# A change to a kernel

A Trainium2 kernel in raw Bass. Each change is traced through the code before it is run; then its result is given, and at the end why.

## The inputs

From the reference program:

~~~python
kernel_name = 'mk_conv_seq_d2_conv_nchw96_d1e003'
~~~

The reference program's inputs, by name, type and shape:

~~~text
x: float32 [16, 96, 64, 64]
L0_conv_fc1_w: float32 [96, 96]
L0_conv_fc1_b: float32 [96]
L0_conv_fc1_s: float32 [96]
L0_conv_fc1_t: float32 [96]
L0_conv_ew: float32 [192, 192]
L0_conv_eb: float32 [192]
L0_conv_es: float32 [192]
L0_conv_et: float32 [192]
L0_conv_fc2_w: float32 [96, 192]
L0_conv_fc2_b: float32 [96]
L0_conv_fc2_s: float32 [96]
L0_conv_fc2_t: float32 [96]
L1_conv_w1: float32 [576, 96]
L1_conv_g1: float32 [576]
L1_conv_b1: float32 [576]
L1_conv_m1: float32 [576]
L1_conv_v1: float32 [576]
L1_conv_wd: float32 [576, 1, 3, 3]
L1_conv_gd: float32 [576]
L1_conv_bd: float32 [576]
L1_conv_md: float32 [576]
L1_conv_vd: float32 [576]
L1_conv_w2: float32 [96, 576]
L1_conv_g2: float32 [96]
L1_conv_b2: float32 [96]
L1_conv_m2: float32 [96]
L1_conv_v2: float32 [96]
~~~

## The kernel

This version passes the check below. Parts that the changes do not touch are left out, as marked.

~~~python
import concourse.bass as bass
from concourse import mybir
from contextlib import ExitStack
B, C, H, W = 16, 96, 64, 64
WS = 8
NODES = WS * WS
O = 2 * C
KN = 8
HID = 576
FULL, HALF = HID // 128, HID % 128
PAIRS = (H // WS) * (W // WS) // 2
CHUNKS = H // WS
PPC = PAIRS // CHUNKS
CW = WS * W
STRIP = 16
STRIPS = H // STRIP
SLOTS = PAIRS // STRIPS
TAPS = 9
MISC = 3
PADW = W + 2
ONE128 = 128
NPAIRS, NSTRIPS = B * PAIRS, B * STRIPS
def valid(v, n):
    return not isinstance(v, int) or 0 <= v < n
FC1_AT = {5: (0, 7), 6: (1, 0), 13: (1, 1), 14: (1, 2), 21: (1, 3), 22: (1, 4), 29: (1, 5), 30: (1, 6)}
SSQ_AT = {2: (0, 5), 3: (0, 6), 6: (0, 7), 10: (1, 0), 18: (1, 1), 19: (1, 2), 22: (1, 3), 26: (1, 4)}
FC1_FIRST = {16: (1, 0), 17: (1, 1), 19: (1, 2), 20: (1, 3), 22: (1, 4), 29: (1, 5), 30: (1, 6)}
SSQ_FIRST = {17: (1, 0), 18: (1, 1), 20: (1, 2), 22: (1, 3), 26: (1, 4)}
NORMS_AT = 7
INV_AT = {8: 0}
ROWS_AT = 9
XN_AT = {11: 0, 12: 1, 13: 2, 14: 3}
# ... lines 33 to 36 left out
RELU2_AT = {6: [0], 7: [1], 10: [2], 11: [3, 4]}
W2_AT = {12: 0, 14: 1, 15: 2, 16: 3}
TAP_COUNTS = [5, 4, 5, 5, 5, 5, 6, 5]
ORDER = ('ssq', 'fc1', 'inv', 'fc2', 'w1', 'w2')
ADD_AT = {o + 1: q for o, q in W2_AT.items() if q % 2 == 1}
STORE_AT = {o + 2: q for o, q in W2_AT.items() if q % 2 == 1}
FIRST = [(g, k) for k in range(1, TAPS) for g in (0, 1)]
SECOND = [(g, k) for k in range(1, TAPS) for g in (2, 3, 4)]
TAP_AT = {2 + n: (FIRST + SECOND)[sum(TAP_COUNTS[:n]):sum(TAP_COUNTS[:n + 1])]
          for n in range(SLOTS)}
def w1_slot(gr, m):
    return next(o for o, parts in W1_AT.items() if (gr, m) in parts)
def due_in(table, b, p):
    found = []
    for o in sorted(table, reverse=True):
        if (p - o) % SLOTS == 0:
            k = (p - o) // SLOTS - 2
            if valid(STRIPS * b + k, NSTRIPS):
                found.append((o, k % STRIPS, STRIPS * b + k, table[o]))
    return found
def misc_jobs(b, p):
    jobs = []
    half = p // 16
    bi = b + half
# ... lines 61 to 63 left out
    for kind, table in (("ssq", SSQ_FIRST if first else SSQ_AT), ("fc1", FC1_FIRST if first else FC1_AT)):
# ... lines 65 to 67 left out
                jobs.append((kind, b + ahead, c))
    if q in INV_AT and valid(bi, B):
        jobs.append(("inv", bi, c0 + INV_AT[q]))
    if p % 4 == 1:
        bc, c = (b, (p - 5) // 4) if p >= 5 else (b - 1, CHUNKS - 1)
        if valid(bc, B):
            jobs.append(("fc2", bc, c))
# ... lines 75 to 78 left out
    jobs.sort(key=lambda job: ORDER.index(job[0]))
    return jobs
PART_STARTS = (0.25, 0.5, 0.75)
def part_of(jobs, part):
    return [k for k in range(len(jobs)) if sum(k >= f * len(jobs) for f in PART_STARTS) == part]
def jobs_in(b, upto=PAIRS):
    return sum(len(misc_jobs(b, p)) for p in range(16 if b < 0 else 0, upto))
PER_IMAGE = jobs_in(1)
BEFORE = {-1: 0, 0: jobs_in(-1)}
# ... lines 88 to 91 left out
def jobs_before(b):
    return BEFORE[b] if isinstance(b, int) else BEFORE[1] + (b - 1) * PER_IMAGE
def job_at(b, p, kind, which):
    n = 0
    for pp in range(16 if isinstance(b, int) and b < 0 else 0, PAIRS):
        for j in misc_jobs(b, pp):
            n += 1
            if pp == p and j[0] == kind and j[-1] == which:
                return jobs_before(b) + n
    raise AssertionError((b, p, kind, which))
def bank_of(b, p, k):
    if not isinstance(b, int):
        b = 1
    return (jobs_in(b, p) + k) % MISC
def bank_free(b, p, k):
    if not isinstance(b, int):
        b = 1
    i = jobs_in(b, p) + k
    if i >= MISC:
        return MISC
    backs = []
    for n in [] if b < 0 else [jobs_in(0), jobs_in(1)] if b == 1 else [jobs_in(b - 1)]:
        backs += [i + n - j for j in range(n) if j % MISC == i % MISC][-1:]
    return min(backs, default=i + 1)
def when(b, p, ago):
    p -= ago
    return (b, p) if p >= 0 else (b - 1, p + PAIRS)
def tap_number(s, g, k):
    k -= 1
    return s * 5 * (TAPS - 1) + (2 * k + g if g < 2 else 2 * (TAPS - 1) + 3 * k + g - 2) + 1
def due(count):
    return not isinstance(count, int) or count > 0
def build(nc, x, p97, p128, rows97, consts, consts128, consts16, out):
    f32, f16, u32 = mybir.dt.float32, mybir.dt.float16, mybir.dt.uint32
    ALU, ACT, AX = mybir.AluOpType, mybir.ActivationFunctionType, mybir.AxisListType
    ctx = ExitStack()
    with ctx:
        def sb(name, shape, dt=f32):
            return ctx.enter_context(nc.sbuf_tensor(name, shape, dt))
        def pb(name, shape):
            return ctx.enter_context(nc.psum_tensor(name, shape, f32))
        def sem(name):
            return ctx.enter_context(nc.semaphore(name))
        w97 = sb("w97", [C + 1, P97])
        w128 = sb("w128", [128, P128])
        cst = sb("cst", [128, CF])
        ones = sb("ones", [C, 1])
        eye128 = sb("eye128", [128, 128])
        c16 = sb("c16", [128, C16], f16)
        wVU = sb("wVU", [C + 1, 2, O])
        l0sc = sb("l0sc", [C, 2])
        bn = sb("bn", [128, 3, 5])
        sc1, sh1 = sb("sc1", [128, 5]), sb("sh1", [128, 5])
# ... lines 145 to 149 left out
        def col97(k):
            return w97[0:C, k:k + 1]
# ... lines 152 to 162 left out
        eye = cst[:, 81:81 + NODES]
        I2 = c16[:, 0:NODES]
        Imask = c16[:, 64:128]
        negI = c16[:, 192:256]
        LK = c16[:, 256:256 + KN * 128].rearrange("p (k m) -> p k m", k=KN)
# ... lines 168 to 172 left out
        ssq = sb("ssq", [128, 4 * PPC])
# ... lines 174 to 177 left out
        rows_dram = nc.dram_tensor("rows_dram", [2, 4 * CW], f32, kind="Internal").ap()
# ... lines 179 to 181 left out
        feat = sb("feat", [128, 2, 128], f16)
        featT = sb("featT", [128, 2, NODES], f16)
        VU = sb("VU", [128, 2, 2, O])
        MV = sb("MV", [128, 2, 2, (KN + 1) * NODES])
        g = sb("g", [128, 2, 3, NODES, KN + 1])
        gflat = g[:, 0].rearrange("p c n k -> p (c n k)")
        c16f = gflat[:, 0:C16]
        r97 = g[0:C + 1, 1].rearrange("p c n k -> p (c n k)")[:, 0:3 * O]
        hid = sb("hid", [128, 2, PPC, 3, NODES])
# ... lines 191 to 193 left out
        res = sb("res", [C, 2, CW])
        pmisc = [pb(f"pmisc{k}", [128, 512]) for k in range(MISC)]
        pscore = pb("pscore", [128, 512])
        pself = pb("pself", [128, 512])
        pvu = pb("pvu", [128, 512])
        pone = pvu[:, :].rearrange("p (k n) -> p k n", k=KN)
        pg = [pb(f"pg{k}", [128, 512]) for k in range(2)]
# ... lines 201 to 207 left out
        misc_ready, misc_evac = sem("misc_ready"), sem("misc_evac")
# ... lines 209 to 211 left out
        score_ready, top8_ready, idx_ready, a_ready, feat_ready = (sem(n) for n in (
            "score_ready", "top8_ready", "idx_ready", "a_ready", "feat_ready"))
        featT_ready, featT_evac, onehot_in, onehot_ready = (sem(n) for n in (
            "featT_ready", "featT_evac", "onehot_in", "onehot_ready"))
        vu_ready, vu_evac, gather_ready, self_ready, gelu_done, self_gelu = (sem(n) for n in (
            "vu_ready", "vu_evac", "gather_ready", "self_ready", "gelu_done", "self_gelu"))
        sp_passed, pool_passed, dve_passed = sem("sp_passed"), sem("pool_passed"), sem("dve_passed")
        hid_ready, tap0_done, tap_done, relu_done = (sem(n) for n in (
            "hid_ready", "tap0_done", "tap_done", "relu_done"))
        block = ctx.enter_context(nc.Block())
        def image_loop(eng, image, tail):
            image(-1, 16, PAIRS)
            image(0, 0, PAIRS)
            with eng.Fori(1, B - 2, 2) as b:
                image(b, 0, PAIRS)
                image(b + 1, 0, PAIRS)
            image(B - 1, 0, PAIRS)
            image(B, 0, tail)
        @block.sync
        def _(sp):
            xv = x.rearrange("b c row col -> b c (row col)")
            ov = out.rearrange("b c row col -> b c (row col)")
            def load_half(b, h):
                sp.dma_start(xin[:, h, :], xv[b, :, h * 4 * CW:(h + 1) * 4 * CW]).then_inc(xin_load[h], 16)
            sp.dma_start(w97[:, :], p97).then_inc(w97_load, 16)
            load_half(0, 0)
            sp.dma_start(w128[:, :], p128).then_inc(param_load, 16)
            sp.dma_start(r97[:, :], rows97).then_inc(param_load, 16)
            sp.dma_start(cst[:, :], consts).then_inc(param_load, 16)
            sp.dma_start(eye128[:, :], consts128).then_inc(param_load, 16)
            sp.dma_start(c16f[:, :], consts16).then_inc(param_load, 16)
            load_half(0, 1)
            def broadcast_norms(b, p, bi, h):
                n = 2 * bi + h
                fb, fp = when(b, p, ROWS_AT - 8)
                sp.wait_ge(misc_evac, job_at(fb, fp, "inv", 4 * h))
                sp.sem_inc(sp_passed, 1)
                sp.dma_start(rows_dram.rearrange("k (r n) -> (k r) n", n=128), norm_rows[:, :]).then_inc(rows_stored, 16)
                sp.wait_ge(rows_stored, 16 * (n + 1))
                sp.sem_inc(sp_passed, 1)
                if due(count := 4 * n):
                    sp.wait_ge(xn_ready, count)
                sp.sem_inc(sp_passed, 1)
                rows = invb[:, :, :].rearrange("p c n -> p (c n)")
                sp.dma_start(rows[0:C, :], rows_dram[0:1, :].to_broadcast([C, 4 * CW])).then_inc(rows_loaded, 16)
                sp.dma_start(rows[C:C + 1, :], rows_dram[1:2, :]).then_inc(rows_loaded, 16)
            def image(b, p0, p1):
                for p in range(p0, p1):
                    h = 1 if p < 16 else 0
                    if p % 16 == ROWS_AT and valid(b if h else b + 1, B):
                        broadcast_norms(b, p, b if h else b + 1, h)
                    if p in (1, 8) and valid(b, B) and valid(b + 1, B):
                        h = p // 8
                        if due(count := CHUNKS * b + 4 * h + 4):
                            sp.wait_ge(ysq_ready, count)
                        sp.sem_inc(sp_passed, 1)
                        load_half(b + 1, h)
                    for o, t, s, q in due_in(STORE_AT, b, p):
                        sp.wait_ge(out_sum[q // 2], 16 * (s + 1))
                        sp.sem_inc(sp_passed, 1)
                        c = 2 * t + q // 2
                        bs = b if p - o >= 2 * SLOTS else b - 1
                        sp.dma_start(ov[bs, :, c * CW:(c + 1) * CW], res[:, q // 2, :]).then_inc(
                            store_done[q // 2], 16)
            image_loop(sp, image, TAIL)
            for k in range(2):
                sp.wait_ge(store_done[k], 16 * NSTRIPS)
        @block.gpsimd
        def _(pool):
            pool.wait_ge(consts_ready, 2)
            xv = x.rearrange("b c row col -> b c (row col)")
            x1v = x1[:, :, :].rearrange("c row col -> c (row col)")
            def add_input(b, p, bc, c):
                pool.wait_ge(misc_evac, job_at(b, p, "fc2", c))
                pool.sem_inc(pool_passed, 1)
                nc.gpsimd.dma_start(x1v[:, c * CW:(c + 1) * CW], xv[bc, :, c * CW:(c + 1) * CW],
                                    accum_op=ALU.add).then_inc(x1_sum[c % 4], 16)
            def add_x1(b, p, o, t, s, q):
                fb, fp = when(b, p, 1)
                pool.wait_ge(misc_evac, job_at(fb, fp, "w2", q))
                pool.sem_inc(pool_passed, 1)
                c = 2 * t + q // 2
                nc.gpsimd.dma_start(res[:, q // 2, :], x1v[:, c * CW:(c + 1) * CW],
                                    accum_op=ALU.add).then_inc(out_sum[q // 2], 16)
            def inverse_norms(b, p, bi, h):
                n = 2 * bi + h
                fb, fp = when(b, p, 1)
                if due(count := job_at(fb, fp, "ssq", 4 * h + 3)):
                    pool.wait_ge(misc_evac, count)
                if due(count := 32 * n):
                    pool.wait_ge(rows_loaded, count)
                pool.sem_inc(pool_passed, 1)
                inv = norms[:, 0, :]
                nc.gpsimd.tensor_scalar(clamped[:, :], ssq[:, :], 1e-24, None, ALU.max).then_inc(pool_step, 1)
                pool.wait_ge(pool_step, 4 * n + 1)
                nc.gpsimd.tensor_tensor(inv, clamped[:, :], expo[:, 0:1].to_broadcast([128, 4 * PPC]),
                                        ALU.pow).then_inc(pool_step, 1)
                pool.wait_ge(pool_step, 4 * n + 2)
                nc.gpsimd.tensor_tensor(sqn[:, 0, :], ssq[:, :], inv, ALU.mult).then_inc(pool_step, 1)
                pool.wait_ge(pool_step, 4 * n + 3)
                nc.gpsimd.tensor_tensor(sqn[:, 1, :], sqn[:, 0, :], inv, ALU.mult).then_inc(pool_step, 1)
                pool.wait_ge(pool_step, 4 * n + 4)
                pool.sem_inc(pool_passed, 1)
                nc.gpsimd.tensor_scalar(norms[:, 1, :], sqn[:, 1, :], -0.5, None, ALU.mult).then_inc(inv_ready, 1)
            def stationary_copy(bi, c):
                pool.wait_ge(xn_ready, CHUNKS * bi + c + 1)
                if due(count := PPC * (CHUNKS * bi + c - 3)):
                    pool.wait_ge(score_ready, count)
                pool.sem_inc(pool_passed, 1)
                nc.gpsimd.tensor_copy(xs[0:C, c % 4, :], xn[0:C, c % 4, :]).then_inc(xs_ready, 1)
            def image(b, p0, p1):
                for p in range(p0, p1):
                    h = 1 if p < 16 else 0
                    bi = b if h else b + 1
                    if p % 16 == NORMS_AT and valid(bi, B):
                        inverse_norms(b, p, bi, h)
                    for o, t, s, q in due_in(ADD_AT, b, p):
                        add_x1(b, p, o, t, s, q)
                    if p % 16 in XN_AT and valid(bi, B):
                        stationary_copy(bi, 4 * h + XN_AT[p % 16])
                    if p % 4 == 1:
                        bc, c = (b, (p - 5) // 4) if p >= 5 else (b - 1, CHUNKS - 1)
                        if valid(bc, B):
                            add_input(b, p, bc, c)
            image_loop(pool, image, TAIL)
        @block.tensor
        def _(pe):
            def shared_job(b, p, k, job):
# ... lines 340 to 351 left out
                elif kind == "ssq":
                    bi, c = job[1:]
                    if due(count := CHUNKS * bi + c + 1):
                        pe.wait_ge(ysq_ready, count)
                    for j in range(PPC):
                        last = nc.tensor.matmul(ps[:, j:j + 1], ysq[:, c % 2, j * 128:(j + 1) * 128], ones[:, :],
                                                start=True, stop=True)
                elif kind == "inv":
                    bi, c = job[1:]
                    pe.wait_ge(inv_ready, 2 * bi + c // 4 + 1)
                    last = nc.tensor.matmul(ps[0:8 * PPC, 0:128], norms[:, :, :].rearrange("p k j -> p (k j)"),
                                            eye128[:, :], start=True, stop=True)
                elif kind == "fc2":
                    bc, c = job[1:]
                    if due(count := PAIRS * bc + PPC * (c + 1)):
                        pe.wait_ge(hid_ready, count)
                    hc = hid[:, c % 2]
                    pw = ps[0:C, :].rearrange("p (q win n) -> p q win n", q=PPC, win=2)
                    for w in range(2):
                        nc.tensor.matmul(pw[:, :, w, :], fc2T[:, 1 + w, :], hc[:, :, 2, :], start=(w == 0),
                                         stop=False)
                    last = nc.tensor.matmul(ps[0:C, :].rearrange("p (q n) -> p q n", q=PPC), fc2T[:, 0, :],
                                            hc[:, :, 0:2, :].rearrange("p q win n -> p q (win n)"), start=False,
                                            stop=True)
                elif kind == "w1":
                    t, s, (gr, m) = job[1:]
                    if gr == 0 and m == 0:
                        for c in range(2 * t + 1 if t else 0, min(2 * t + 2, CHUNKS - 1) + 1):
                            pe.wait_ge(x1_sum[c % 4], 8 * (s - t) + 16 * (c // 4 + 1))
                    top = STRIP * t - 1
                    if gr < FULL:
# ... lines 383 to 407 left out
            def pair(p):
                p %= PAIRS
                return p // PPC, (p % PPC) * 128
            def scores(b, P, p):
                c, o = pair(p)
                if o == 0:
                    if due(count := CHUNKS * b + p // PPC + 1):
                        pe.wait_ge(xs_ready, count)
                if due(count := P):
                    pe.wait_ge(idx_ready, count)
                S = pscore[:, 0:NODES]
                for w in range(2):
                    at = slice(o + 64 * w, o + 64 * w + 64)
                    nc.tensor.matmul(S[64 * w:64 * w + 64, :], xs[:, c % 4, at], xn[:, c % 4, at], start=True, stop=False)
                for w in range(2):
                    last = nc.tensor.matmul(S[64 * w:64 * w + 64, :], Imask, negI, start=False, stop=True)
                last.then_inc(score_ready, 1)
            def feature_transpose(P, p):
                if due(count := P + 1):
                    pe.wait_ge(feat_ready, count)
                if due(count := P - 2):
                    pe.wait_ge(self_gelu, count)
                if due(count := P):
                    pe.wait_ge(featT_evac, count)
                nc.tensor.matmul(pself[:, 256:320], feat[:, p % 2, :], I2,
                                 start=True, stop=True).then_inc(featT_ready, 1)
            def expand(P, p):
                if due(count := P + 1):
                    pe.wait_ge(featT_evac, count)
                if due(count := P):
                    pe.wait_ge(vu_evac, count)
                for k in range(KN):
                    last = nc.tensor.matmul(pone[:, k, :], LK[:, k, :], featT[:, p % 2, :], start=True, stop=True)
                last.then_inc(onehot_in, 1)
            def values(P, p):
                c, o = pair(p)
                if due(count := P + 1):
                    pe.wait_ge(onehot_ready, count)
                for w in range(2):
                    nodes = y[:, c, o + NODES * w:o + NODES * (w + 1)]
                    for k in range(2):
                        h = 64 * (w ^ k)
                        last = nc.tensor.matmul(pvu[h:h + 64, O * w:O * (w + 1)], nodes, wVU[:, k, :], start=True,
                                                stop=True)
                last.then_inc(vu_ready, 1)
            def gather(P, p, part):
                n = 3 * P + part
                if due(count := n - 1):
                    pe.wait_ge(gelu_done, count)
                ps = pg[(3 * p + part) % 2]
                r = p % 2
                cols = [MV[:, r, w, 0:KN * NODES] for w in range(2)]
                if part < 2:
                    last = nc.tensor.matmul(ps[:, :], VU[:, r, part, 0:ONE128], cols[part], start=True, stop=True)
                else:
                    for w in range(2):
                        last = nc.tensor.matmul(ps[64 * w:64 * w + 64, :], VU[:, r, w, ONE128:O], cols[w],
                                                start=True, stop=True)
                last.then_inc(gather_ready, 1)
            def self_full(P, p):
                r = p % 2
                if due(count := P):
                    pe.wait_ge(self_gelu, count)
                pe.wait_ge(featT_evac, P + 3 if not isinstance(P, int) else min(P + 3, NPAIRS))
                for w in range(2):
                    nc.tensor.matmul(pself[:, 64 * w:64 * w + 64], VU[:, r, w, 0:ONE128], MV[:, r, w, KN * NODES:],
                                     start=True, stop=True)
            def self_half(P, p):
                r = p % 2
                for w in range(2):
                    last = nc.tensor.matmul(pself[64 * w:64 * w + 64, 128:192], VU[:, r, w, ONE128:O],
                                            MV[:, r, w, KN * NODES:], start=True, stop=True)
                last.then_inc(self_ready, 1)
            pe.wait_ge(consts_ready, 1)
            def image(b, p0, p1):
                for p in range(p0, p1):
                    P = PAIRS * b + p
                    if isinstance(b, int) and b == -1 and p == 16 + NORMS_AT:
                        pe.wait_ge(consts_ready, 2)
                    jobs = misc_jobs(b, p)
                    if valid(P + 3, NPAIRS):
                        scores(b, P + 3, p + 3)
                    if valid(P, NPAIRS):
                        if due(count := P + 1):
                            pe.wait_ge(onehot_ready, count)
                        if due(count := P + 1):
                            pe.wait_ge(vu_evac, count)
                        gather(P, p, 0)
                    if valid(P + 2, NPAIRS):
                        feature_transpose(P + 2, p + 2)
                    for k in part_of(jobs, 0):
                        shared_job(b, p, k, jobs[k])
                    if valid(P + 1, NPAIRS):
                        expand(P + 1, p + 1)
                    if valid(P, NPAIRS):
                        gather(P, p, 1)
                    for k in part_of(jobs, 1):
                        shared_job(b, p, k, jobs[k])
                    for k in part_of(jobs, 2) + part_of(jobs, 3):
                        shared_job(b, p, k, jobs[k])
                    if valid(P, NPAIRS):
                        self_full(P, p)
                    if valid(P + 1, NPAIRS):
                        values(P + 1, p + 1)
                    if valid(P, NPAIRS):
                        gather(P, p, 2)
                    if valid(P, NPAIRS):
                        self_half(P, p)
            image_loop(pe, image, TAIL)
        @block.scalar
        def _(act):
            def shared_evac(b, p, k, job):
                n = jobs_before(b) + jobs_in(b if isinstance(b, int) else 1, p) + k
                ps = pmisc[bank_of(b, p, k)]
                kind = job[0]
                act.wait_ge(misc_ready, n + 1)
                if kind == "fc1":
                    bi, c = job[1:]
                    if due(count := PAIRS * (bi - 1) + PPC * (c + 1)):
                        act.wait_ge(vu_ready, count)
                    if due(count := CHUNKS * (bi - 1) + c + 1):
                        act.wait_ge(xn_ready, count)
# ... lines 530 to 535 left out
                elif kind == "ssq":
                    bi, c = job[1:]
                    if c % 4 == 0:
                        if due(count := 2 * bi + c // 4):
                            act.wait_ge(inv_ready, count)
                    nc.scalar.activation(ssq[:, (c % 4) * PPC:(c % 4 + 1) * PPC], ps[:, 0:PPC],
                                         ACT.Copy).then_inc(misc_evac, 1)
                elif kind == "inv":
                    bi, c = job[1:]
                    if due(count := 16 * (2 * bi + c // 4)):
                        act.wait_ge(rows_stored, count)
                    nc.scalar.activation(norm_rows[:, :], ps[0:8 * PPC, 0:128], ACT.Copy).then_inc(misc_evac, 1)
                elif kind == "fc2":
                    bc, c = job[1:]
                    src = ps[0:C, :].rearrange("p (win row col) -> p win row col", win=WS, row=WS)
                    dst = x1[:, c * WS:(c + 1) * WS, :].rearrange("p row (win col) -> p win row col", win=WS)
                    nc.scalar.activation(dst, src, ACT.Identity, bias=l0sc[:, 1:2]).then_inc(misc_evac, 1)
                elif kind == "w1":
                    t, s, (gr, m) = job[1:]
                    if m == 0:
                        if due(count := tap_number(s - 1, gr, TAPS - 1)):
                            act.wait_ge(tap_done, count)
                    sc, sh = sc1[:, gr:gr + 1], sh1[:, gr:gr + 1]
                    if gr < FULL:
# ... lines 560 to 570 left out
                    else:
# ... lines 572 to 576 left out
                        else:
# ... lines 578 to 580 left out
                            for u in range(2):
# ... lines 582 to 586 left out
                                last = nc.scalar.activation(
                                    hpad[h:h + 64, gr, r0:r1, 1:W + 1],
                                    ps[h:h + 64, o:o + (r1 - r0) * W].rearrange("p (row col) -> p row col", col=W),
                                    ACT.Relu, bias=sh[h:h + 64, :], scale=sc[h:h + 64, :])
                            last.then_inc(misc_evac, 1)
                else:
                    t, s, q = job[1:]
                    cc = q // 2
                    if q % 2 == 0:
                        if due(count := 16 * s):
                            act.wait_ge(store_done[cc], count)
                    nc.scalar.activation(res[:, cc, (q % 2) * 4 * W:(q % 2 + 1) * 4 * W], ps[0:C, 0:4 * W],
                                         ACT.Identity, bias=sc2[:, 1:2]).then_inc(misc_evac, 1)
            def featT_copy(P, p):
                act.wait_ge(featT_ready, P + 1)
                if due(count := P - 1):
                    act.wait_ge(onehot_in, count)
                nc.scalar.activation(featT[:, p % 2, :], pself[:, 256:320], ACT.Copy).then_inc(featT_evac, 1)
            def feature_square(P, p):
                act.wait_ge(a_ready, P + 1)
                nc.scalar.activation(feat[:, p % 2, 2 * KN:4 * KN], feat[:, p % 2, 0:2 * KN], ACT.Square).then_inc(feat_ready, 1)
            def onehot(P, p):
                act.wait_ge(onehot_in, P + 1)
                if due(count := P - 1):
                    act.wait_ge(self_ready, count)
                for w in range(2):
                    h = 64 * w
                    last = nc.scalar.activation(MV[h:h + 64, p % 2, w, 0:KN * NODES].rearrange("p (n k) -> p n k", k=KN),
                                                pone[h:h + 64, :, :].rearrange("p k n -> p n k"), ACT.Relu,
                                                bias=nbias[h:h + 64, :], scale=1.0)
                last.then_inc(onehot_ready, 1)
            def vu_copy(P, p):
                act.wait_ge(vu_ready, P + 1)
                r = p % 2
                nc.scalar.activation(VU[:, r, :, :], pvu[:, 0:2 * O].rearrange("p (win o) -> p win o", win=2),
                                     ACT.Copy).then_inc(vu_evac, 1)
            def gelu(P, p, part):
                act.wait_ge(gather_ready, 3 * P + part + 1)
                if part == 0:
                    if due(count := P - 1):
                        act.wait_ge(hid_ready, count)
                nc.scalar.activation(g[:, p % 2, part, :, 0:KN],
                                     pg[(3 * p + part) % 2][:, :].rearrange("p (n k) -> p n k", k=KN),
                                     ACT.Gelu).then_inc(gelu_done, 1)
            def gelu_self(P, p):
                act.wait_ge(self_ready, P + 1)
                nc.scalar.activation(g[:, p % 2, :, :, KN],
                                     pself[:, 0:192].rearrange("p (c n) -> p c n", c=3),
                                     ACT.Gelu).then_inc(self_gelu, 1)
            def tap0(b, p, o, t, gr):
                m = 2 if gr < FULL else 1
                fb, fp = when(b, p, o - w1_slot(gr, m))
                act.wait_ge(misc_evac, job_at(fb, fp, "w1", (gr, m)))
                rows = STRIP if gr < FULL else STRIP // 2
                nc.scalar.activation(acc[:, t % 2, gr, 0:rows * W].rearrange("p (row col) -> p row col", col=W),
                                     hpad[:, gr, 0:rows, 0:W], ACT.Copy, scale=wd[:, gr, 0:1]).then_inc(tap0_done, 1)
            def relu2(s, par, gr):
                if due(count := tap_number(s, gr, TAPS - 1)):
                    act.wait_ge(tap_done, count)
                n = STRIP * W if gr < FULL else STRIP * W // 2
                nc.scalar.activation(acc[:, par, gr, 0:n], acc[:, par, gr, 0:n], ACT.Relu,
                                     bias=shd[:, gr:gr + 1], scale=scd[:, gr:gr + 1]).then_inc(relu_done, 1)
# ... lines 649 to 653 left out
            def image(b, p0, p1):
                for p in range(p0, p1):
                    P = PAIRS * b + p
                    if isinstance(b, int) and b == -1 and p == 16 + NORMS_AT:
                        act.wait_ge(consts_ready, 2)
                    jobs = misc_jobs(b, p)
                    h = 1 if p < 16 else 0
                    bi = b if h else b + 1
                    if valid(P, NPAIRS):
                        gelu(P, p, 0)
                    if valid(P + 2, NPAIRS):
                        featT_copy(P + 2, p + 2)
                    for k in part_of(jobs, 0):
                        shared_evac(b, p, k, jobs[k])
                    for o, t, s, groups in due_in(TAP0_AT, b, p):
                        for gr in groups:
                            tap0(b, p, o, t, gr)
                    if valid(P + 1, NPAIRS):
                        onehot(P + 1, p + 1)
                    if valid(P, NPAIRS):
                        gelu(P, p, 1)
                    for k in part_of(jobs, 1):
                        shared_evac(b, p, k, jobs[k])
                    for k in part_of(jobs, 2) + part_of(jobs, 3):
                        shared_evac(b, p, k, jobs[k])
                    if valid(P + 1, NPAIRS):
                        vu_copy(P + 1, p + 1)
                    if valid(P + 3, NPAIRS):
                        feature_square(P + 3, p + 3)
                    if valid(P, NPAIRS):
                        gelu(P, p, 2)
                        gelu_self(P, p)
                    for o, t, s, groups in due_in(TAP0_LATE, b, p):
                        for gr in groups:
                            tap0(b, p, o, t, gr)
                    for _, t, s, groups in due_in(RELU2_AT, b, p):
                        for gr in groups:
                            relu2(s, t % 2, gr)
            image_loop(act, image, TAIL)
        @block.vector
        def _(dve):
            steps = [0]
            def step(ins):
                steps[0] += 1
                ins.then_inc(dve_setup, 1)
                dve.wait_ge(dve_setup, steps[0])
# ... lines 700 to 711 left out
            nc.vector.memset(expo[:, :], -0.5)
            dve.wait_ge(param_load, 80)
            EPS = 1e-5
            nc.vector.tensor_scalar(bn[:, 0, :], bnp[:, 3, :], EPS, None, ALU.add).then_inc(bn_sqrt_in, 1)
            nc.vector.tensor_scalar(bn[:, 1, :], bnp[:, 7, :], EPS, None, ALU.add).then_inc(bn_sqrt_in, 1)
            nc.vector.tensor_scalar(tmp2[:, 0:1], col97(V97 + 9), EPS, None, ALU.add).then_inc(bn_sqrt_in, 1)
            nc.vector.tensor_scalar(v2_row, v2_row, EPS, None, ALU.add).then_inc(bn_sqrt_in, 1)
            step(nc.vector.tensor_copy(c16[:, :], c16f[:, :]))
            for r in range(2):
                for w in range(2):
                    v, u = 64 * w, 64 * (1 - w)
                    nc.vector.tensor_copy(MV[v:v + 64, r, w, KN * NODES:], eye[v:v + 64, :])
                    nc.vector.tensor_copy(MV[u:u + 64, r, w, KN * NODES:], eye[u:u + 64, :])
                    step(nc.vector.tensor_copy(MV[u:u + 64, r, w, 0:KN * NODES].rearrange("p (n k) -> p n k", k=KN),
                                               eye[u:u + 64, :].unsqueeze(2).to_broadcast([64, NODES, KN])))
            es = r97[:, 0:O]
            step(nc.vector.tensor_tensor(wVU[:, 1, :], r97[:, O:2 * O], r97[:, 2 * O:3 * O], ALU.subtract))
            step(nc.vector.tensor_tensor(wVU[:, 1, :], wVU[:, 1, :], es, ALU.mult))
            step(nc.vector.tensor_tensor(wVU[:, 0, :], r97[:, 2 * O:3 * O], es, ALU.mult))
            step(nc.vector.tensor_tensor(wVU[C:C + 1, 1, :], wVU[C:C + 1, 1, :],
                                         w97[C:C + 1, 0:O], ALU.add))
            dve.wait_ge(bn_sqrt_out, 3)
            step(nc.vector.reciprocal(bn[:, 0:2, :], bn[:, 0:2, :]))
            step(nc.vector.reciprocal(tmp2[:, 0:1], tmp2[:, 0:1]))
# ... lines 736 to 746 left out
            def largest(P, p):
                if due(count := P + 1):
                    dve.wait_ge(score_ready, count)
                dve.sem_inc(dve_passed, 1)
                nc.vector.max(top8[:, p % 2, :], pscore[:, 0:NODES]).then_inc(top8_ready, 1)
            def indices(P, p):
                r = p % 2
                if due(count := P + 1):
                    dve.wait_ge(top8_ready, count)
                dve.sem_inc(dve_passed, 1)
                nc.vector.max_index(idx[:, r, :], top8[:, r, :], pscore[:, 0:NODES]).then_inc(idx_ready, 1)
            def feature_a(P, p):
                r = p % 2
                if due(count := P + 1):
                    dve.wait_ge(idx_ready, count)
                if due(count := P - 1):
                    dve.wait_ge(featT_ready, count)
                nc.vector.scalar_tensor_tensor(out=feat[:, r, 0:2 * KN].rearrange("p (win k) -> p win k", win=2),
                                               in0=idx[:, r, :].unsqueeze(1).to_broadcast([128, 2, KN]),
                                               scalar=-32.0, in1=maskw, op0=ALU.add, op1=ALU.mult).then_inc(a_ready, 1)
            def normalise(b, p, bi, c):
                dve.wait_ge(rows_loaded, 32 * (2 * bi + c // 4 + 1))
                if due(count := PPC * (CHUNKS * bi + c - 3)):
                    dve.wait_ge(score_ready, count)
                if due(count := CHUNKS * bi + c - 3):
                    dve.wait_ge(xs_ready, count)
                nc.vector.tensor_tensor(xn[:, c % 4, :], y[:, c, :], invb[:, c % 4, :], ALU.mult).then_inc(xn_ready, 1)
            def maxima(P, p):
                c, j, r = (p % PAIRS) // PPC, p % PPC, p % 2
                if due(count := P + 1):
                    dve.wait_ge(self_gelu, count)
                nc.vector.tensor_reduce(hid[:, c % 2, j, :, :], g[:, r], op=ALU.max, axis=AX.X).then_inc(hid_ready, 1)
            def tap(s, sp_, gr, k):
                dy, dx = k // 3, k % 3
                n = STRIP if gr < FULL else STRIP // 2
                src = hpad[:, gr, dy:dy + n, dx:dx + W]
                dst = acc[:, sp_, gr, 0:n * W].rearrange("p (row col) -> p row col", col=W)
                wk = wd[:, gr, k:k + 1]
                if k == 1:
                    dve.wait_ge(tap0_done, 5 * s + gr + 1)
                else:
                    dve.wait_ge(tap_done, tap_number(s, gr, k - 1))
                nc.vector.scalar_tensor_tensor(out=dst, in0=src, scalar=wk, in1=dst, op0=ALU.mult,
                                               op1=ALU.add).then_inc(tap_done, 1)
            def image(b, p0, p1):
                for p in range(p0, p1):
                    P = PAIRS * b + p
                    taps = [(s, t % 2, gr, k) for _, t, s, entries in due_in(TAP_AT, b, p) for gr, k in entries]
                    new = valid(P + 3, NPAIRS)
                    h = 1 if p < 16 else 0
                    bi = b if h else b + 1
                    for a in taps[0:2]:
                        tap(*a)
                    if new:
                        largest(P + 3, p + 3)
                    if p % 16 in XN_AT and valid(bi, B):
                        normalise(b, p, bi, 4 * h + XN_AT[p % 16])
                    for a in taps[2:3]:
                        tap(*a)
                    if new:
                        indices(P + 3, p + 3)
                    for a in taps[3:4]:
                        tap(*a)
                    if new:
                        feature_a(P + 3, p + 3)
                    if valid(P - 1, NPAIRS):
                        maxima(P - 1, p - 1)
                    for a in taps[4:]:
                        tap(*a)
            image_loop(dve, image, TAIL)
TAIL = SLOTS + max(STORE_AT) + 1
P97 = C + HID + 12
P128 = 12 * C + 45 + 40
CF = 81 + NODES
C16 = 256 + KN * 128
def kernel(**inputs):
# ... lines 823 to 826 left out
    def l0(n):
        return f["L0_conv_" + n]
    def l1(n):
        return f["L1_conv_" + n]
    def grouped(v):
        v = v.reshape(HID, -1)
        full = v[:FULL * 128].reshape(FULL, 128, -1).transpose(1, 0, 2)
        half = np.concatenate([v[FULL * 128:]] * 2, 0)[:, None, :]
        return np.concatenate([full, half], 1)
# ... lines 836 to 860 left out
    eye = np.eye(NODES, dtype=np.float32)
# ... lines 862 to 880 left out
    args = [nc.dram_tensor(f"in_{n}_dram", a.shape, mybir.dt.from_np(a.dtype), kind="ExternalInput").ap()
            for n, a in arrays.items()]
    out = nc.dram_tensor("out_0_dram", f["x"].shape, mybir.dt.float32, kind="ExternalOutput").ap()
# ... lines 884 to 887 left out
~~~

## The check

Each version is built for the chip and then run in the instruction-level simulator with its race detector on. The run must end, and the outputs must be finite and agree with the reference within bounds. A version can fail by a data race, a semaphore race, a deadlock, NaN or inf, wrong values, a read of memory that it has not written, or a refusal by the build. The simulator fills memory that was never written with NaN and refuses most reads of bytes that still belong to an earlier tile.

## Change 1, to the kernel above

~~~diff
--- before.py
+++ after.py
@@ -16,7 +16,7 @@
 STRIPS = H // STRIP
 SLOTS = PAIRS // STRIPS
 TAPS = 9
-MISC = 3
+MISC = 4
 PADW = W + 2
 ONE128 = 128
 NPAIRS, NSTRIPS = B * PAIRS, B * STRIPS
@@ -37,7 +37,8 @@
 RELU2_AT = {6: [0], 7: [1], 10: [2], 11: [3, 4]}
 W2_AT = {12: 0, 14: 1, 15: 2, 16: 3}
 TAP_COUNTS = [5, 4, 5, 5, 5, 5, 6, 5]
-ORDER = ('ssq', 'fc1', 'inv', 'fc2', 'w1', 'w2')
+SELF_AT = {0: 'self_full', 2: 'self_half'}
+ORDER = ('ssq', 'fc1', 'inv', 'self_full', 'self_half', 'fc2', 'w1', 'w2')
 ADD_AT = {o + 1: q for o, q in W2_AT.items() if q % 2 == 1}
 STORE_AT = {o + 2: q for o, q in W2_AT.items() if q % 2 == 1}
 FIRST = [(g, k) for k in range(1, TAPS) for g in (0, 1)]
@@ -68,6 +69,8 @@
                 jobs.append((kind, b + ahead, c))
     if q in INV_AT and valid(bi, B):
         jobs.append(("inv", bi, c0 + INV_AT[q]))
+    if p % 4 in SELF_AT and valid(b, B):
+        jobs.append((SELF_AT[p % 4], b, p // PPC))
     if p % 4 == 1:
         bc, c = (b, (p - 5) // 4) if p >= 5 else (b - 1, CHUNKS - 1)
         if valid(bc, B):
@@ -138,7 +141,7 @@
         ones = sb("ones", [C, 1])
         eye128 = sb("eye128", [128, 128])
         c16 = sb("c16", [128, C16], f16)
-        wVU = sb("wVU", [C + 1, 2, O])
+        wVU = sb("wVU", [C + 1, 3, O])
         l0sc = sb("l0sc", [C, 2])
         bn = sb("bn", [128, 3, 5])
         sc1, sh1 = sb("sc1", [128, 5]), sb("sh1", [128, 5])
@@ -182,8 +185,9 @@
         feat = sb("feat", [128, 2, 128], f16)
         featT = sb("featT", [128, 2, NODES], f16)
         VU = sb("VU", [128, 2, 2, O])
-        MV = sb("MV", [128, 2, 2, (KN + 1) * NODES])
-        g = sb("g", [128, 2, 3, NODES, KN + 1])
+        MV = sb("MV", [128, 2, 2, KN * NODES])
+        g = sb("g", [128, 2, 3, NODES, KN])
+        gself = sb("gself", [128, 2, PPC, 3, NODES])
         gflat = g[:, 0].rearrange("p c n k -> p (c n k)")
         c16f = gflat[:, 0:C16]
         r97 = g[0:C + 1, 1].rearrange("p c n k -> p (c n k)")[:, 0:3 * O]
@@ -194,7 +198,6 @@
         res = sb("res", [C, 2, CW])
         pmisc = [pb(f"pmisc{k}", [128, 512]) for k in range(MISC)]
         pscore = pb("pscore", [128, 512])
-        pself = pb("pself", [128, 512])
         pvu = pb("pvu", [128, 512])
         pone = pvu[:, :].rearrange("p (k n) -> p k n", k=KN)
         pg = [pb(f"pg{k}", [128, 512]) for k in range(2)]
@@ -213,8 +216,8 @@
             "score_ready", "top8_ready", "idx_ready", "a_ready", "feat_ready"))
         featT_ready, featT_evac, onehot_in, onehot_ready = (sem(n) for n in (
             "featT_ready", "featT_evac", "onehot_in", "onehot_ready"))
-        vu_ready, vu_evac, gather_ready, self_ready, gelu_done, self_gelu = (sem(n) for n in (
-            "vu_ready", "vu_evac", "gather_ready", "self_ready", "gelu_done", "self_gelu"))
+        vu_ready, vu_evac, gather_ready, gelu_done, chunk_ready = (sem(n) for n in (
+            "vu_ready", "vu_evac", "gather_ready", "gelu_done", "chunk_ready"))
         sp_passed, pool_passed, dve_passed = sem("sp_passed"), sem("pool_passed"), sem("dve_passed")
         hid_ready, tap0_done, tap_done, relu_done = (sem(n) for n in (
             "hid_ready", "tap0_done", "tap_done", "relu_done"))
@@ -363,8 +366,8 @@
                                             eye128[:, :], start=True, stop=True)
                 elif kind == "fc2":
                     bc, c = job[1:]
-                    if due(count := PAIRS * bc + PPC * (c + 1)):
-                        pe.wait_ge(hid_ready, count)
+                    if due(count := CHUNKS * bc + c + 1):
+                        pe.wait_ge(chunk_ready, count)
                     hc = hid[:, c % 2]
                     pw = ps[0:C, :].rearrange("p (q win n) -> p q win n", q=PPC, win=2)
                     for w in range(2):
@@ -373,6 +376,15 @@
                     last = nc.tensor.matmul(ps[0:C, :].rearrange("p (q n) -> p q n", q=PPC), fc2T[:, 0, :],
                                             hc[:, :, 0:2, :].rearrange("p q win n -> p q (win n)"), start=False,
                                             stop=True)
+                elif kind == "self_full":
+                    bi, c = job[1:]
+                    last = nc.tensor.matmul(ps[:, :], wVU[:, 2, 0:ONE128], y[:, c, :], start=True, stop=True)
+                elif kind == "self_half":
+                    bi, c = job[1:]
+                    yc = y[:, c, :].rearrange("p (q win n) -> p q win n", q=PPC, win=2)
+                    for w in range(2):
+                        last = nc.tensor.matmul(ps[64 * w:64 * w + 64, 0:PPC * NODES].rearrange("p (q n) -> p q n", q=PPC),
+                                                wVU[:, 2, ONE128:O], yc[:, :, w, :], start=True, stop=True)
                 elif kind == "w1":
                     t, s, (gr, m) = job[1:]
                     if gr == 0 and m == 0:
@@ -425,11 +437,9 @@
             def feature_transpose(P, p):
                 if due(count := P + 1):
                     pe.wait_ge(feat_ready, count)
-                if due(count := P - 2):
-                    pe.wait_ge(self_gelu, count)
                 if due(count := P):
                     pe.wait_ge(featT_evac, count)
-                nc.tensor.matmul(pself[:, 256:320], feat[:, p % 2, :], I2,
+                nc.tensor.matmul(pscore[:, 256:320], feat[:, p % 2, :], I2,
                                  start=True, stop=True).then_inc(featT_ready, 1)
             def expand(P, p):
                 if due(count := P + 1):
@@ -456,7 +466,7 @@
                     pe.wait_ge(gelu_done, count)
                 ps = pg[(3 * p + part) % 2]
                 r = p % 2
-                cols = [MV[:, r, w, 0:KN * NODES] for w in range(2)]
+                cols = [MV[:, r, w, :] for w in range(2)]
                 if part < 2:
                     last = nc.tensor.matmul(ps[:, :], VU[:, r, part, 0:ONE128], cols[part], start=True, stop=True)
                 else:
@@ -464,20 +474,6 @@
                         last = nc.tensor.matmul(ps[64 * w:64 * w + 64, :], VU[:, r, w, ONE128:O], cols[w],
                                                 start=True, stop=True)
                 last.then_inc(gather_ready, 1)
-            def self_full(P, p):
-                r = p % 2
-                if due(count := P):
-                    pe.wait_ge(self_gelu, count)
-                pe.wait_ge(featT_evac, P + 3 if not isinstance(P, int) else min(P + 3, NPAIRS))
-                for w in range(2):
-                    nc.tensor.matmul(pself[:, 64 * w:64 * w + 64], VU[:, r, w, 0:ONE128], MV[:, r, w, KN * NODES:],
-                                     start=True, stop=True)
-            def self_half(P, p):
-                r = p % 2
-                for w in range(2):
-                    last = nc.tensor.matmul(pself[64 * w:64 * w + 64, 128:192], VU[:, r, w, ONE128:O],
-                                            MV[:, r, w, KN * NODES:], start=True, stop=True)
-                last.then_inc(self_ready, 1)
             pe.wait_ge(consts_ready, 1)
             def image(b, p0, p1):
                 for p in range(p0, p1):
@@ -505,14 +501,10 @@
                         shared_job(b, p, k, jobs[k])
                     for k in part_of(jobs, 2) + part_of(jobs, 3):
                         shared_job(b, p, k, jobs[k])
-                    if valid(P, NPAIRS):
-                        self_full(P, p)
                     if valid(P + 1, NPAIRS):
                         values(P + 1, p + 1)
                     if valid(P, NPAIRS):
                         gather(P, p, 2)
-                    if valid(P, NPAIRS):
-                        self_half(P, p)
             image_loop(pe, image, TAIL)
         @block.scalar
         def _(act):
@@ -545,6 +537,17 @@
                     if due(count := 16 * (2 * bi + c // 4)):
                         act.wait_ge(rows_stored, count)
                     nc.scalar.activation(norm_rows[:, :], ps[0:8 * PPC, 0:128], ACT.Copy).then_inc(misc_evac, 1)
+                elif kind == "self_full" or kind == "self_half":
+                    bi, c = job[1:]
+                    if kind == "self_full":
+                        if due(count := CHUNKS * bi + c - 1):
+                            act.wait_ge(chunk_ready, count)
+                        src = ps[:, :].rearrange("p (q win n) -> p q win n", q=PPC, win=2)
+                        dst = gself[:, c % 2, :, 0:2, :]
+                    else:
+                        src = ps[:, 0:PPC * NODES].rearrange("p (q n) -> p q n", q=PPC)
+                        dst = gself[:, c % 2, :, 2, :]
+                    nc.scalar.activation(dst, src, ACT.Gelu).then_inc(misc_evac, 1)
                 elif kind == "fc2":
                     bc, c = job[1:]
                     src = ps[0:C, :].rearrange("p (win row col) -> p win row col", win=WS, row=WS)
@@ -601,17 +604,17 @@
                 act.wait_ge(featT_ready, P + 1)
                 if due(count := P - 1):
                     act.wait_ge(onehot_in, count)
-                nc.scalar.activation(featT[:, p % 2, :], pself[:, 256:320], ACT.Copy).then_inc(featT_evac, 1)
+                nc.scalar.activation(featT[:, p % 2, :], pscore[:, 256:320], ACT.Copy).then_inc(featT_evac, 1)
             def feature_square(P, p):
                 act.wait_ge(a_ready, P + 1)
                 nc.scalar.activation(feat[:, p % 2, 2 * KN:4 * KN], feat[:, p % 2, 0:2 * KN], ACT.Square).then_inc(feat_ready, 1)
             def onehot(P, p):
                 act.wait_ge(onehot_in, P + 1)
-                if due(count := P - 1):
-                    act.wait_ge(self_ready, count)
+                if due(count := 3 * P - 3):
+                    act.wait_ge(gather_ready, count)
                 for w in range(2):
                     h = 64 * w
-                    last = nc.scalar.activation(MV[h:h + 64, p % 2, w, 0:KN * NODES].rearrange("p (n k) -> p n k", k=KN),
+                    last = nc.scalar.activation(MV[h:h + 64, p % 2, w, :].rearrange("p (n k) -> p n k", k=KN),
                                                 pone[h:h + 64, :, :].rearrange("p k n -> p n k"), ACT.Relu,
                                                 bias=nbias[h:h + 64, :], scale=1.0)
                 last.then_inc(onehot_ready, 1)
@@ -625,14 +628,9 @@
                 if part == 0:
                     if due(count := P - 1):
                         act.wait_ge(hid_ready, count)
-                nc.scalar.activation(g[:, p % 2, part, :, 0:KN],
+                nc.scalar.activation(g[:, p % 2, part, :, :],
                                      pg[(3 * p + part) % 2][:, :].rearrange("p (n k) -> p n k", k=KN),
                                      ACT.Gelu).then_inc(gelu_done, 1)
-            def gelu_self(P, p):
-                act.wait_ge(self_ready, P + 1)
-                nc.scalar.activation(g[:, p % 2, :, :, KN],
-                                     pself[:, 0:192].rearrange("p (c n) -> p c n", c=3),
-                                     ACT.Gelu).then_inc(self_gelu, 1)
             def tap0(b, p, o, t, gr):
                 m = 2 if gr < FULL else 1
                 fb, fp = when(b, p, o - w1_slot(gr, m))
@@ -682,7 +680,6 @@
                         feature_square(P + 3, p + 3)
                     if valid(P, NPAIRS):
                         gelu(P, p, 2)
-                        gelu_self(P, p)
                     for o, t, s, groups in due_in(TAP0_LATE, b, p):
                         for gr in groups:
                             tap0(b, p, o, t, gr)
@@ -719,12 +716,12 @@
             step(nc.vector.tensor_copy(c16[:, :], c16f[:, :]))
             for r in range(2):
                 for w in range(2):
-                    v, u = 64 * w, 64 * (1 - w)
-                    nc.vector.tensor_copy(MV[v:v + 64, r, w, KN * NODES:], eye[v:v + 64, :])
-                    nc.vector.tensor_copy(MV[u:u + 64, r, w, KN * NODES:], eye[u:u + 64, :])
-                    step(nc.vector.tensor_copy(MV[u:u + 64, r, w, 0:KN * NODES].rearrange("p (n k) -> p n k", k=KN),
+                    u = 64 * (1 - w)
+                    step(nc.vector.tensor_copy(MV[u:u + 64, r, w, :].rearrange("p (n k) -> p n k", k=KN),
                                                eye[u:u + 64, :].unsqueeze(2).to_broadcast([64, NODES, KN])))
             es = r97[:, 0:O]
+            step(nc.vector.tensor_tensor(wVU[:, 2, :], r97[:, O:2 * O], es, ALU.mult))
+            step(nc.vector.tensor_tensor(wVU[C:C + 1, 2, :], wVU[C:C + 1, 2, :], w97[C:C + 1, 0:O], ALU.add))
             step(nc.vector.tensor_tensor(wVU[:, 1, :], r97[:, O:2 * O], r97[:, 2 * O:3 * O], ALU.subtract))
             step(nc.vector.tensor_tensor(wVU[:, 1, :], wVU[:, 1, :], es, ALU.mult))
             step(nc.vector.tensor_tensor(wVU[:, 0, :], r97[:, 2 * O:3 * O], es, ALU.mult))
@@ -773,9 +770,16 @@
                 nc.vector.tensor_tensor(xn[:, c % 4, :], y[:, c, :], invb[:, c % 4, :], ALU.mult).then_inc(xn_ready, 1)
             def maxima(P, p):
                 c, j, r = (p % PAIRS) // PPC, p % PPC, p % 2
-                if due(count := P + 1):
-                    dve.wait_ge(self_gelu, count)
+                if due(count := 3 * P + 3):
+                    dve.wait_ge(gelu_done, count)
                 nc.vector.tensor_reduce(hid[:, c % 2, j, :, :], g[:, r], op=ALU.max, axis=AX.X).then_inc(hid_ready, 1)
+            def join_self(b, p, bc, c):
+                if due(count := PAIRS * bc + PPC * (c + 1)):
+                    dve.wait_ge(hid_ready, count)
+                fb, fp = when(b, p, p % PPC + PPC - max(SELF_AT))
+                dve.wait_ge(misc_evac, job_at(fb, fp, "self_half", c))
+                dve.sem_inc(dve_passed, 1)
+                nc.vector.tensor_tensor(hid[:, c % 2], hid[:, c % 2], gself[:, c % 2], ALU.max).then_inc(chunk_ready, 1)
             def tap(s, sp_, gr, k):
                 dy, dx = k // 3, k % 3
                 n = STRIP if gr < FULL else STRIP // 2
@@ -811,6 +815,10 @@
                         feature_a(P + 3, p + 3)
                     if valid(P - 1, NPAIRS):
                         maxima(P - 1, p - 1)
+                    if p % PPC == 0:
+                        bc, c = (b, p // PPC - 1) if p else (b - 1, CHUNKS - 1)
+                        if valid(bc, B):
+                            join_self(b, p, bc, c)
                     for a in taps[4:]:
                         tap(*a)
             image_loop(dve, image, TAIL)
~~~

### Trace

1. The diff in order.
- `MISC` 3→4, so `pmisc0..3`. `SELF_AT`/`ORDER`: two job kinds, at p%4 = 0 and 2.
- `misc_jobs`: appends the self jobs.
- `wVU` gets a third slice.
- `MV` and `g` lose the self column; `gself` [128,2,4,3,64] is new.
- `pself` is gone; `self_ready` and `self_gelu` are gone; `chunk_ready` is new.
- fc2 waits on `chunk_ready`; new self matmuls go into `pmisc`.
- `feature_transpose`: loses the `self_gelu` wait, writes `pscore[:, 256:320]`.
- `gather` reads the whole of `MV`; the old self functions and calls are removed.
- ACT: self evacuation into `gself`; `featT_copy` reads `pscore`; `onehot` waits `gather_ready`; `gelu` writes all of g; `gelu_self` is removed.
- DVE: setup of `MV` and `wVU[:, 2]`; `maxima` waits `gelu_done`; `join_self` is added.

2. PSUM space. Banks are 4 pmisc + pscore + pvu + 2 pg = 8, each 2 KiB. The 8 banks are exactly filled, which is legal.

3. Is the self value right? Formerly V and U at the same node were added: y·(wVU0 + wVU1) = y·(k2·es + (k1−k2)·es + bias), which is k1·es + bias. The new slice is `r97[:, O:2*O]` times `es`, plus `w97[C:C+1, 0:O]` on row C. These are equal. Both are written in DVE setup with `step`. For the layout, `self_full` gives 512 columns as (q, win, n), and `self_half` puts window w in partitions 64w with 4·64 = 256 columns. Destinations `gself[..., 0:2, :]` and `[..., 2, :]` match `hid`'s (q, 3, n). The operands hold.

4. Setup aliases: `c16f` needs C16 = 256 + 1024 = 1280 elements and g now has 3·64·8 = 1536; `r97` needs 576. Both fit.

5. Is y present for `self_full` at p = 4c, and kept through `self_half` at 4c+2? `scores` for chunk c was issued at p = 4c−3 after waiting `xs_ready` 8b+c+1. That follows `xn_ready`, whose producer read `y[:, c]`. The overwriting fc1 evacuation waits `vu_ready` ≥ 32(bi−1)+4(c+1), that is `values` of pair 4c+3. The PE issues that at p = 4c+2 after the jobs, and matmuls complete in program order by the PSUM page of the Trainium skill. So y is covered on both sides.

6. `gself` reuse. Evacuation of chunk c waits `chunk_ready` ≥ 8b+c−1, so chunk c−2 has been joined. At b=0 the counts are c=0: −1, c=1: 0 (no wait), c=2: 1, c=7: 6. `join_self` at p=4: ago = 0+4−2 = 2, so the job is at p=2, `self_half` chunk 0. At p=0 it is (b−1, 30), chunk 7. It also waits `hid_ready` 32·bc+4(c+1), right after `maxima(P-1)`. For c=7 that is 32(bc+1). `hid` reuse: `maxima` of the first pair of chunk c+2 waits on its gelu, which follows a gather issued behind fc2 of chunk c at p = 4c+5. The ordering stands.

7. Removed waits around `MV`, `g` and `VU`. `onehot(P)` needs `gather(P-2, 2)`: 3(P−2)+3 = 3P−3, matching. `maxima` waits 3P+3, all three parts. `vu_copy(P+1)` waits `values(P+1)`, issued after `gather(P-1, 2)`. Each count is exact.

8. Deadlock through `chunk_ready`? ACT at p=4c needs the DVE join of p=4(c−1), which needs the ACT evacuation of p=4c−6. The PE's fc2 at 4c+5 needs the DVE join at 4c+4, which needs gelu of pair 4c+3, already issued. There is no cycle in the printed lines. The left-out lines of `shared_job` hold its bank wait, and cannot be checked; `bank_free` follows `MISC`.

9. The bank move. `pscore` is [128, 512] fp32, one whole bank. Its users are now: PE `scores` (columns 0:64), DVE `largest` and `indices` (0:64), PE `feature_transpose` (256:320), ACT `featT_copy` (256:320). The columns are disjoint, but the PSUM page of the Trainium skill says any two engines on one bank and quadrant collide, reads against reads included, whatever the columns. All four touch all 128 partitions. Is each cross-engine pair ordered?

10. Pair PE transpose against DVE reads, at P=4. PE order: `scores(7)`, `gather(4,0)`, `feature_transpose(6)`. `scores(7)` raises `score_ready` to 8. DVE `largest(7)` waits `score_ready` 8 and then reads the bank; `indices(7)` reads it after `top8_ready` 8. `feature_transpose(6)` waits only `feat_ready` 7 and `featT_evac` 6. `feat_ready` 7 comes from `feature_square(6)`, behind `a_ready` 7, behind `idx_ready` 7: that is pair 6, not pair 7. `gather(4,0)` waits `onehot_ready` 5, `vu_evac` 5 and `gelu_done` 11, none of which depends on `largest(7)` or `indices(7)`. Nothing orders the PE write of the bank against the DVE reads for pair 7. `idx_ready` 8 would be needed, and the PE first asks for at least 8 in `scores(8)`, one trip later. In later trips, a DVE held by its two early taps makes the overlap easy.

11. Pair ACT copy against DVE reads: `featT_copy(6)` waits `featT_ready` 7 and `onehot_in` 5. No DVE semaphore covers pair 7's max, so this pair is unordered too.

12. Pair PE scores against ACT copy: `scores(8)` in the next trip waits `idx_ready` 7 or 8 and `xs_ready`. The last `featT_evac` wait before it is `expand(5)` with 6, i.e. `featT_copy(5)`. `featT_copy(6)` raises 7, and nothing before `scores(8)` waits for that. `scores(8)` needs `indices(7)`; `feature_a(7)` waits `featT_ready`, but comes after it. This is a third unordered pair.

13. Was such ordering kept before? The removed `self_full` waited `featT_evac` P+3 and `feature_transpose` waited `self_gelu` P−2, both between disjoint columns of `pself`. Those guards served the bank, and the new bank has no counterpart.

14. Weighing: the arithmetic, the counts for `MV`, `g`, `hid` and `gself`, and the eight-bank total hold. The bank sharing in `pscore` leaves three cross-engine pairs unordered from the first pairs on, beginning with the transpose against `largest` of the next pair. The forecast is a race report as a PSUM bank conflict, before any value is compared.

Verdict before the run: it fails with a data race (chance of passing: 9 in 100).

### Result

The version failed with a data race.

~~~text
PsumBankConflict: PSUM bank conflict (core 0): PE WRITE(pscore) and the earlier DVE READ(pscore) both use PSUM bank 4, partitions 0-31, and nothing orders them: the earlier instruction is DVE instruction #51 and engine PE is only synchronized with DVE instructions through #48.
Prior Instruction I-13361 : DVE MaxIndex out=[dt.uint32@idx_set+8:[[16, 128], [1, 8]]] in=[dt.float32@top8_set+8:[[16, 128], [1, 8]], dt.float32@pscore_set:[[512, 128], [1, 64]]]  update:S[idx_ready]++1
Current Instruction I-1211 :  PE Matmult wait:S[feat_ready]>=1 out=[dt.float32@pscore_set+256:[[512, 128], [1, 64]]] in=[dt.float16@c16_set:[[1280, 128], [1, 64]], dt.float16@feat_set:[[256, 128], [1, 128]]] start_tensor_calc=True stop_tensor_calc=True tile_size=(128, 128) tile_position=(0, 0)  update:S[featT_ready]++1
~~~

## Trying a fix

Step 10 found this fault: the Matmult at `pscore_set+256` is `feature_transpose`, and DVE #51 is the `MaxIndex` of `indices` for the next pair, while PE knows DVE only through #48. Steps 11 and 12 add the `featT_copy` pairs; moving the transpose into `pscore` caused all three.

~~~diff
--- before.py
+++ after.py
@@ -428,4 +428,6 @@
                 if due(count := P):
                     pe.wait_ge(idx_ready, count)
+                if due(count := P):
+                    pe.wait_ge(featT_evac, count)
                 S = pscore[:, 0:NODES]
                 for w in range(2):
@@ -482,6 +484,4 @@
                         pe.wait_ge(consts_ready, 2)
                     jobs = misc_jobs(b, p)
-                    if valid(P + 3, NPAIRS):
-                        scores(b, P + 3, p + 3)
                     if valid(P, NPAIRS):
                         if due(count := P + 1):
@@ -492,4 +492,6 @@
                     if valid(P + 2, NPAIRS):
                         feature_transpose(P + 2, p + 2)
+                    if valid(P + 3, NPAIRS):
+                        scores(b, P + 3, p + 3)
                     for k in part_of(jobs, 0):
                         shared_job(b, p, k, jobs[k])
~~~

With the transpose issued before the next pair's `scores`, its `feat_ready` wait covers every earlier DVE read through `a_ready` and `idx_ready`. The new `featT_evac` wait then orders `scores`, and through `score_ready` the later DVE reads, after `featT_copy`. That copy needs only `gather` part 0, the transpose and earlier trips, so no cycle shows. The risks are left-out slot tables that make an earlier ACT job wait for a later tap, and a second fault in the self jobs. Chance of passing: 80 in 100.

The patched version passed the check.

The run confirms the reordered PE issue and the `featT_evac` wait together, not each alone; the patched version was not run on a chip. The patch cures the fault and keeps four `pmisc` banks. It gives up overlap: `scores` now stands behind `gather` part 0, the transpose and `featT_copy`. "Moving the transpose into `pscore` caused all three" is false in steady state: `values` already ordered step 12's pair through `onehot_ready`.

## Why change 1 failed

The columns are disjoint, but the deciding rule, in the Trainium skill's PSUM page, is bank and 32-partition quadrant. Before the change `pself` had only PE and ACT users, and `pscore` only PE and DVE, ordered by `score_ready` and `idx_ready`. A chip would be harmed whenever the two accesses overlap: that page reports `PSUM_COLLISION` and wrong read data for a TensorE write against a VectorE read. How often they overlap here: not run.

The trace in hindsight. The forecast before the first run was right, and step 10 decided it.

Step 12 is false at its numbers: "nothing before `scores(8)` waits for that". `values(5)` waits `onehot_ready` 6, and ACT issues `onehot(5)` after `featT_copy(6)` on a strict FIFO queue. Its "`idx_ready` 7 or 8" is exactly 8. Only in the first trips, before `values` is valid, do the printed lines leave that pair open: `featT_copy(0)` against `scores(2)`, with left-out bank waits undecided. Step 14's "three cross-engine pairs unordered from the first pairs on" repeats the error: in steady state two are unordered.

Step 11's pair, ACT read against DVE read, stands in the code but was not reported. In the patched version `scores` waits for `featT_copy` of the pair before, so the DVE reads that follow `score_ready` come after that copy. The wait is needed there, because `scores` now follows the transpose in the same trip, ahead of `values`.

The patched version keeps `gself`, `join_self`, `chunk_ready` and the four-bank `MISC`, so its pass supports steps 2 to 8 in the simulator.

To carry over. When a PSUM result moves into a bank that other engines already use, check that every cross-engine pair on that bank and quadrant is ordered, by a direct wait or through a chain of waits and in-order engines, even on disjoint columns and for two reads, and compare the pair numbers, since a pipeline may have the next pair's read still running.
